# A change to a kernel

A Trainium2 kernel in Tile for eight cores. Each change is traced through the code before it is run; then its result is given, and at the end why.

## The inputs

From the reference program:

~~~python
kernel_name = 'mk_flamingo_gated_d1_seqx_r8_9073a9'
~~~

The reference program's inputs, by name, type and shape, before any split over the cores:

~~~text
x: bfloat16 [32, 64, 512]
ctx_4096: bfloat16 [32, 64, 512]
g_xattn: bfloat16 [1]
g_ffn: bfloat16 [1]
L0_xattn_Wq: bfloat16 [4096, 512]
L0_xattn_Wk: bfloat16 [1024, 512]
L0_xattn_Wv: bfloat16 [1024, 512]
L0_xattn_Wd: bfloat16 [512, 4096]
L0_ffn_gate_w: bfloat16 [1792, 512]
L0_ffn_gate_su: bfloat16 [1792, 4]
L0_ffn_gate_sv: bfloat16 [4, 512]
L0_ffn_up_w: bfloat16 [1792, 512]
L0_ffn_up_su: bfloat16 [1792, 4]
L0_ffn_up_sv: bfloat16 [4, 512]
L0_ffn_down_w: bfloat16 [512, 1792]
L0_ffn_down_su: bfloat16 [512, 4]
L0_ffn_down_sv: bfloat16 [4, 1792]
~~~

## The kernel

This version passes the check below.

~~~python
import numpy as np
import concourse.bass as bass
import concourse.tile as tile
from concourse import mybir
from concourse.masks import make_identity
from concourse.replica_groups import PhysicalAddress, get_dma_mask_from_physical, logical_to_physical_core_id
BF = mybir.dt.bfloat16
F32 = mybir.dt.float32
ALU = mybir.AluOpType
ACTF = mybir.ActivationFunctionType
AX = mybir.AxisListType
C8 = ("core_a", "core_b", "hbm")
C4 = ("core_a", "core_b")
def input_shard_spec():
    return {
        "x": (C8, None, None),
        "ctx_4096": (C8, None, None),
        "L0_xattn_Wq": (C8, None),
        "L0_xattn_Wk": (C8, None),
        "L0_xattn_Wv": (C8, None),
        "L0_xattn_Wd": (C8, None),
        "L0_ffn_gate_w": (C4, "hbm"),
        "L0_ffn_gate_su": (C4, None),
        "L0_ffn_gate_sv": (None, "hbm"),
        "L0_ffn_up_w": (C4, "hbm"),
        "L0_ffn_up_su": (C4, None),
        "L0_ffn_up_sv": (None, "hbm"),
        "L0_ffn_down_w": (C8, None),
        "L0_ffn_down_su": (C8, None),
    }
def kernel(tc, ins, outs):
    nc = tc.nc
    out = outs[0]
    PE, DVE, ACT, POOL, SP = nc.tensor, nc.vector, nc.scalar, nc.gpsimd, nc.sync
    scale = 128.0 ** -0.5
    def copy(eng, o, i):
        if eng is ACT:
            ACT.copy(o, i)
        else:
            eng.tensor_copy(o, i)
    with tc.sbuf_pool(name="sb", bufs=1) as sb, tc.psum_pool(name="ps", bufs=1) as ps:
        wqG = [sb.tile([128, 2, 8, 2, 256], BF, name=f"wqG{i}") for i in range(2)]
        wdG = sb.tile([128, 2, 8, 32, 32], BF, name="wdG")
        guG = sb.tile([128, 2, 8, 896], BF, name="guG")
        dG = sb.tile([128, 8, 896], BF, name="dG")
        pieces = [(0, 0, 512), (1, 0, 256), (1, 256, 512)]
        land = [sb.tile([128, 8, hi - lo], BF, name=f"land{i}") for i, (_, lo, hi) in enumerate(pieces)]
        kG_ = sb.tile([128, 4096], BF, name="kG", tag="big0")
        kG = [kG_[:, 1024 * a : 1024 * b].rearrange("p (r k c) -> p r k c", r=8, k=b - a) for a, b in ((0, 1), (1, 2), (2, 4))]
        vG = sb.tile([128, 2, 8, 2, 128], BF, name="vG", tag="big1")
        def mmps(name, dt=F32, n=512):
            return ps.tile([128, n], dt, name=name, tag="mm", bufs=3)
        def sps(name, dt=F32, n=512):
            return ps.tile([128, n], dt, name=name, tag="S", bufs=1)
        def tps(name, n=1024, dt=BF):
            return ps.tile([128, n], dt, name=name, tag="T", bufs=1)
        def avps(name, dt=F32, n=512):
            return ps.tile([128, n], dt, name=name, tag="AV", bufs=3)
        ET = mybir.EngineType
        with tc.manual_schedule(engines={ET.PE, ET.DVE, ET.Activation, ET.Pool}):
            warm = sb.tile([128, 512], BF, name="warm", tag="P", bufs=2)
            DVE.memset(warm[:], 0.0)
            wps = avps("wps")
            for _ in range(4):
                PE.matmul(wps[:], warm[:, 0:128], warm[:], start=True, stop=True)
            ident = sb.tile([128, 128], BF, name="ident")
            make_identity(nc, ident[:])
            wkv = sb.tile([128, 2, 512], BF, name="wkv", tag="rB", bufs=2)
            SP.dma_start(wkv[:, 0], ins["L0_xattn_Wk"][:, :])
            ctx = sb.tile([128, 2, 512], BF, name="ctx", tag="o2a")
            ACT.dma_start(ctx[:], ins["ctx_4096"].rearrange("(t b) s d -> (b s) t d", t=2))
            SP.dma_start(wkv[:, 1], ins["L0_xattn_Wv"][:, :])
            x = sb.tile([128, 2, 512], BF, name="x")
            SP.dma_start(x[:], ins["x"].rearrange("(t b) s d -> (b s) t d", t=2))
            sus = sb.tile([112, 2, 4, 4], BF, name="sus")
            ACT.dma_start(sus[:, 0], ins["L0_ffn_gate_su"].rearrange("(p t) r -> p t r", t=4))
            ACT.dma_start(sus[:, 1], ins["L0_ffn_up_su"].rearrange("(p t) r -> p t r", t=4))
            wq0 = sb.tile([128, 2, 512], BF, name="wq0")
            wq1 = sb.tile([128, 8, 128], BF, name="wq1")
            mask = sb.tile([128, 64], F32, name="mask")
            gg = sb.tile([1, 2], BF, name="gg")
            svs = sb.tile([128, 4, 32], BF, name="svs", tag="Pn", bufs=2)
            def load_sv(eng, j):
                eng.dma_start(
                    svs[32 * j : 32 * j + 4],
                    ins["L0_ffn_up_sv" if j > 1 else "L0_ffn_gate_sv"].rearrange("r (q k s) -> k r q s", q=4, k=2)[j % 2],
                )
            load_sv(POOL, 0)
            load_sv(POOL, 1)
            def load_small():
                DVE.memset(gg[:], 0.0)
                SP.dma_start(gg[:, 0:1], ins["g_xattn"].rearrange("(a b) -> a b", a=1))
                SP.dma_start(gg[:, 1:2], ins["g_ffn"].rearrange("(a b) -> a b", a=1))
            def load_wq1():
                DVE.memset(wq1[:, 0, 0:1], 0.0)
                for q in range(4):
                    SP.dma_start(
                        wq1[32 * q : 32 * q + 32],
                        ins["L0_xattn_Wq"][256:512, :].rearrange("(b r) (q f) -> q r b f", r=32, q=4)[q],
                    )
            eps = 1e-5
            mhalf = sb.tile([128, 1], F32, name="mhalf")
            DVE.memset(mhalf[:], -0.5)
            ones1 = sb.tile([1, 128], BF, name="ones1")
            DVE.memset(ones1[:], 1.0)
            dsu = sb.tile([128, 2, 32], BF, name="dsu")
            susx = sb.tile([112, 4, 128], BF, name="susx")
            DVE.memset(susx[:], 0.0)
            with tc.collective(
                replica_groups=[list(range(8))],
                shared_outs=[kG_[:], vG[:], wqG[0][:], wqG[1][:], wdG[:], guG[:], dG[:], *[t[:] for t in land]],
                sems=17,
            ) as cc:
                AG = "R p f -> S p R f"
                def gather(dst, src, k):
                    cc.remote_dma_broadcast_einops(dst, src, remote_sem=cc.sems[k], repeat=AG)
                    cc.wait_inc(cc.sems[k], 16, acquire=[dst])
                kvT = [sb.tile([128, 4, 128], BF, name=f"kvT{i}", tag="PT", bufs=2) for i in range(2)]
                def kv_turn(i, k0, k1, p):
                    for kt in range(k0, k1):
                        PE.transpose(
                            p[:, (kt - k0) * 128 : (kt - k0 + 1) * 128], wkv[:, i, kt * 128 : kt * 128 + 128], ident[:]
                        )
                    DVE.tensor_copy(kvT[i][:, k0:k1].rearrange("p a b -> p (a b)"), p[:, 0 : (k1 - k0) * 128])
                flat = "p r a b -> p r (a b)"
                ksend = ((0, 1, 4), (1, 2, 9), (2, 4, 13))
                kv_turn(0, 0, 1, avps("kTp0", BF, 512))
                DVE.memset(wq0[:, 0, 0:1], 0.0)
                SP.dma_start(wq0[:], ins["L0_xattn_Wq"][0:256, :].rearrange("(t p) i -> p t i", p=128))
                load_sv(SP, 2)
                load_sv(SP, 3)
                kv_turn(0, 1, 4, avps("kTp1", BF, 512))
                for i, (k0, k1, sem) in enumerate(ksend):
                    gather(
                        kG[i].rearrange(flat),
                        kvT[0][:, k0:k1].rearrange("p a b -> p (a b)"),
                        sem,
                    )
                wps2 = avps("wps2")
                PE.matmul(wps2[:], warm[:, 0:128], warm[:], start=True, stop=True)
                ctxT = sb.tile([128, 4, 256], BF, name="ctxT", tag="QT", bufs=2)
                for h, eng in ((0, DVE), (1, ACT)):
                    p = sps("ctxTp1", BF) if h else tps("ctxTp0", 512)
                    for kt in range(2):
                        for t in range(2):
                            PE.transpose(
                                p[:, kt * 256 + t * 128 : kt * 256 + (t + 1) * 128],
                                ctx[:, t, (2 * h + kt) * 128 : (2 * h + kt + 1) * 128],
                                ident[:],
                            )
                    copy(eng, ctxT[:, 2 * h : 2 * h + 2].rearrange("p a b -> p (a b)"), p[:])
                kv_turn(1, 0, 4, mmps("vTp", BF))
                for i in range(2):
                    gather(vG[:, i].rearrange(flat), kvT[1][:, 2 * i : 2 * i + 2].rearrange("p a b -> p (a b)"), (5, 16)[i])
                load_small()
                POOL.memset(mask[:], 0.0)
                for h in range(2):
                    m_ = mask[64 * h : 64 * h + 64, :]
                    POOL.affine_select(
                        out=m_, in_=m_, compare_op=ALU.is_ge, fill=-1e30, base=0, pattern=[[-1, 64]], channel_multiplier=1
                    )
                wqT_ = sb.tile([128, 2, 4, 256], BF, name="wqT", tag="o4a")
                wqT = [wqT_[:, i] for i in range(2)]
                def wq_send(i, half):
                    gather(
                        wqG[i][:, half].rearrange(flat),
                        wqT[i][:, 2 * half : 2 * half + 2].rearrange("p a b -> p (a b)"),
                        ((0, 10), (1, 12))[i][half],
                    )
                def wq_own0():
                    p = sps("wqTp", BF, 1024)
                    for kt in range(4):
                        for t in range(2):
                            PE.transpose(
                                p[:, (kt * 2 + t) * 128 : (kt * 2 + t + 1) * 128],
                                wq0[:, t, :].rearrange("p (j k) -> p k j", k=4)[:, kt],
                                ident[:],
                            )
                    copy(DVE, wqT[0].rearrange("p a b -> p (a b)"), p[:])
                    for half in range(2):
                        wq_send(0, half)
                def wq_own1(half):
                    ks = slice(2 * half, 2 * half + 2)
                    DVE.transpose(
                        wqT[1][:, ks].rearrange("p k (b r) -> p b k r", r=32),
                        wq1[:].rearrange("p b (s k) -> p b k s", k=4)[:, :, ks],
                    )
                    wq_send(1, half)
                wd = sb.tile([128, 2, 32, 32], BF, name="wd")
                gur = sb.tile([128, 2, 14, 64], BF, name="gur")
                dw = sb.tile([128, 2, 14, 32], BF, name="dw", tag="rB", bufs=2)
                dsv = sb.tile([64, 14, 32], BF, name="dsv")
                def load_wd(c):
                    POOL.memset(wd[:, c, 0, 0:1], 0.0)
                    for q in range(4):
                        SP.dma_start(
                            wd[32 * q : 32 * q + 32, c],
                            ins["L0_xattn_Wd"].rearrange("(c r) (h q s) -> c q r h s", c=2, q=4, s=32)[c, q],
                        )
                def load_small_down():
                    POOL.memset(dsu[:], 0.0)
                    POOL.memset(dsv[:, 0, 0:1], 0.0)
                    for q in range(4):
                        SP.dma_start(
                            dsu[32 * q : 32 * q + 32, :, 4 * q : 4 * q + 4],
                            ins["L0_ffn_down_su"].rearrange("(r c) k -> r c k", c=2),
                        )
                    for c in range(2):
                        for q in range(4):
                            SP.dma_start(
                                dsv[32 * c + 4 * q : 32 * c + 4 * q + 4],
                                ins["L0_ffn_down_sv"].rearrange("k (t q s) -> q k t s", q=4, s=32)[q],
                            )
                def load_ffn():
                    POOL.memset(gur[:, 0, 0, 0:1], 0.0)
                    POOL.memset(gur[:, 1, 0, 0:1], 0.0)
                    POOL.memset(dw[:, 0, 0, 0:1], 0.0)
                    for w in range(2):
                        for q in range(4):
                            SP.dma_start(
                                gur[32 * q : 32 * q + 32, w],
                                ins["L0_ffn_up_w" if w else "L0_ffn_gate_w"].rearrange(
                                    "(c r) (q f) -> q r c f", r=32, q=4
                                )[q],
                            )
                    for q in range(4):
                        SP.dma_start(
                            dw[32 * q : 32 * q + 32],
                            ins["L0_ffn_down_w"].rearrange("(r c) (t q s) -> q r c t s", c=2, q=4, s=32)[q],
                        )
                def wqW(hp, g, kt, h2):
                    c = slice(h2 * 128, h2 * 128 + 128)
                    return wqG[hp][:, kt // 2, g, kt % 2, c]
                def layernorm(src, parts, sfx):
                    st = sb.tile([128, 6], F32, name=f"st{sfx}", tag="st", bufs=2)
                    mv = sb.tile([128, 2], F32, name=f"mv{sfx}", tag="mv", bufs=2)
                    ve = sb.tile([128, 1], F32, name=f"ve{sfx}", tag="ve", bufs=2)
                    rs = sb.tile([128, 1], F32, name=f"rs{sfx}", tag="rs", bufs=2)
                    DVE.bn_stats(st[:], src)
                    DVE.bn_aggr(mv[:], st[:])
                    DVE.tensor_scalar(ve[:], mv[:, 1:2], eps, None, ALU.add)
                    POOL.tensor_tensor(rs[:], ve[:], mhalf[:], ALU.pow)
                    return lambda: [DVE.tensor_scalar(d, s, mv[:, 0:1], rs[:], ALU.subtract, ALU.mult) for d, s in parts]
                tg = sb.tile([128, 2], F32, name="tg")
                suT = sb.tile([128, 4, 112], BF, name="suT")
                dsuT = sb.tile([64, 128], BF, name="dsuT")
                gsc = sb.tile([128, 4, 448], F32, name="gsc")
                dsc = sb.tile([128, 2, 448], F32, name="dsc")
                def gates():
                    gp_ = sps("gp")
                    PE.matmul(gp_[:, 0:2], ones1[:], gg[:], start=True, stop=True)
                    ACT.activation(tg[:], gp_[:, 0:2], ACTF.Tanh)
                for w in range(2):
                    ACT.copy(
                        susx[:].rearrange("p t (w k c) -> p w t k c", w=2, k=2)[:, w, :, :, 0:4],
                        sus[:, w].unsqueeze(2).to_broadcast([112, 4, 2, 4]),
                    )
                def su_turn():
                    p = tps("suTp", 1024)
                    for t in range(4):
                        PE.transpose(p[:, t * 112 : t * 112 + 112], susx[:, t, :], ident[0:112, 0:112])
                    copy(ACT, suT[:].rearrange("p b c -> p (b c)"), p[:, 0:448])
                def scale_outers():
                    os_ = [tps("outer0", 512, F32), avps("outer1"), sps("outer2"), avps("outer3")]
                    for j in range(4):
                        r = slice(32 * j, 32 * j + 4)
                        PE.matmul(
                            os_[j][:, 0:448],
                            svs[r].rearrange("r q s -> r (q s)"),
                            suT[r].rearrange("r t p -> r p t"),
                            start=True,
                            stop=True,
                        )
                    return [lambda j=j: copy(ACT, gsc[:, j], os_[j][:, 0:448]) for j in (2, 0, 1, 3)]
                xn = sb.tile([128, 2, 512], BF, name="xn", tag="rB", bufs=2)
                ln = [
                    layernorm(
                        x[:, t],
                        [(xn[:, t].rearrange("p (k j) -> p k j", k=4), x[:, t].rearrange("p (j k) -> p k j", k=4))],
                        f"a{t}",
                    )
                    for t in range(2)
                ]
                for f in ln:
                    f()
                KT = sb.tile([128, 8, 256], BF, name="KT", tag="o4c")
                kp = [mmps(f"kp{gp}") if gp < 3 else avps("kp3") for gp in range(4)]
                for i, (k0, k1, _) in enumerate(ksend):
                    for gp in range(4):
                        for gi in range(2):
                            for kt in range(k0, k1):
                                PE.matmul(
                                    kp[gp][:, gi * 256 : gi * 256 + 256],
                                    kG[i][:, 2 * gp + gi, kt - k0, :],
                                    ctxT[:, kt, :],
                                    start=gi == 0 and kt == 0,
                                    stop=gi == 1 and kt == 3,
                                )
                        if k1 == 4:
                            if gp == 1:
                                gsc_copies = scale_outers()
                                for _ in range(2):
                                    gsc_copies.pop(0)()
                            copy(
                                DVE if gp % 2 else ACT,
                                KT[:, 2 * gp : 2 * gp + 2, :].rearrange("p a b -> p (a b)"),
                                kp[gp][:],
                            )
                    if k0 == 0:
                        su_turn()
                def turn_xn():
                    p = tps("xnTp")
                    for kt in range(4):
                        for t2 in range(2):
                            PE.transpose(
                                p[:, kt * 256 + t2 * 128 : kt * 256 + (t2 + 1) * 128],
                                xn[:, t2, kt * 128 : (kt + 1) * 128],
                                ident[:],
                            )
                    copy(DVE, xnT[:].rearrange("p a b -> p (a b)"), p[:])
                V = sb.tile([128, 2, 1024], BF, name="V", tag="o4e")
                xnT = sb.tile([128, 4, 256], BF, name="xnT", tag="o2a")
                wq_own0()
                load_wq1()
                load_wd(0)
                turn_xn()
                for _ in range(2):
                    gsc_copies.pop(0)()
                vp = [mmps(f"vp{i}") if i < 3 else avps("vp3") for i in range(4)]
                for i in range(2):
                    for t in range(2):
                        for c in range(2):
                            for kt in (2 * i, 2 * i + 1):
                                PE.matmul(
                                    vp[2 * t + c][:],
                                    ctxT[:, kt, t * 128 : t * 128 + 128],
                                    vG[:, i, 4 * c : 4 * c + 4, kt % 2, :],
                                    start=kt == 0,
                                    stop=kt == 3,
                                )
                            if i:
                                copy(ACT if c else DVE, V[:, t, c * 512 : c * 512 + 512], vp[2 * t + c][:])
                def down_turn():
                    p = mmps("dsuTp", BF, 128)
                    PE.transpose(p[0:64, :], dsu[:].rearrange("p c k -> p (c k)"), ident[:])
                    copy(ACT, dsuT[:], p[0:64, :])
                def down_scale():
                    os_ = [sps("douter0"), mmps("douter1")]
                    for c in range(2):
                        r = slice(32 * c, 32 * c + 16)
                        PE.matmul(os_[c][:, 0:448], dsuT[r, :], dsv[r], start=True, stop=True)
                    for c in range(2):
                        copy(ACT, dsc[:, c], os_[c][:, 0:448])
                wdT = sb.tile([128, 2, 32, 32], BF, name="wdT", tag="o4b")
                def wd_own(c, i):
                    hs = slice(16 * i, 16 * i + 16)
                    DVE.transpose(wdT[:, c, hs], wd[:, c, hs])
                def wd_send(i):
                    gather(
                        wdG[:, i].rearrange(flat),
                        wdT[:, i].rearrange("p a b -> p (a b)"),
                        14 if i else 2,
                    )
                    if i:
                        load_ffn()
                guT = sb.tile([128, 2, 2, 448], BF, name="guT")
                dT = sb.tile([128, 14, 64], BF, name="dT")
                def gu_turn(w):
                    DVE.transpose(
                        guT[:, w].rearrange("p k (c r) -> p c k r", r=32),
                        gur[:, w].rearrange("p c (k s) -> p c k s", k=2),
                    )
                def gu_scale(eng, w, k):
                    eng.tensor_tensor(guT[:, w, k], guT[:, w, k], gsc[:, 2 * w + k], ALU.mult)
                def gu_send(w):
                    gather(guG[:, w], guT[:, w].rearrange("p k c -> p (k c)"), 15 if w else 3)
                def dw_scale(eng):
                    d2 = dw[:].rearrange("p c t s -> p c (t s)")
                    eng.tensor_tensor(d2, d2, dsc[:], ALU.mult)
                def dw_turn():
                    for c in range(2):
                        DVE.transpose(dT[:].rearrange("p t (r c) -> p c t r", c=2)[:, c], dw[:, c])
                    gather(dG[:], dT[:].rearrange("p t o -> p (t o)"), 11)
                guV = [guG[:, w].rearrange("p (h b m) (k c) -> p h b m k c", h=2, b=2, k=2) for w in range(2)]
                dV = dG[:].rearrange("p r (t o) -> p t r o", t=14)
                def guW(w, kt, j, hh):
                    m, k = divmod(kt, 2)
                    if j == 3:
                        return strad[:, w, hh, m, k, :]
                    c = j * 128 - (448 if j > 3 else 0)
                    return guV[w][:, hh, j // 4, m, k, c : c + 128]
                attnT = [sb.tile([128, 4, 8, 2, 64], BF, name=f"attnT{i}", tag=f"big{i}") for i in range(2)]
                QTs, Ds, Ps, Pns, PTs = {}, {}, {}, {}, {}
                def q_mm(u, gi, p, kts):
                    hp, gp = divmod(u, 4)
                    for h2 in range(2):
                        for kt in kts:
                            PE.matmul(
                                p[:, h2 * 256 : h2 * 256 + 256],
                                wqW(hp, 2 * gp + gi, kt, h2),
                                xnT[:, kt, :],
                                start=h2 == 0 and kt == 0,
                                stop=h2 == 1 and kt == 3,
                            )
                early = {}
                def q_proj(u, gi):
                    if gi == 0:
                        QTs[u] = sb.tile([128, 2, 4, 2, 64], BF, name="QT", tag="QT", bufs=2)
                    if (u, gi) in early:
                        p = early.pop((u, gi))
                        q_mm(u, gi, p, (2, 3))
                    else:
                        p = mmps("qp")
                        q_mm(u, gi, p, range(4))
                    return lambda: copy(
                        ACT,
                        QTs[u][:, gi].rearrange("p t h q -> p h t q"),
                        p[:].rearrange("p (h t q) -> p h t q", h=2, t=4),
                    )
                def scores(u):
                    gp = u % 4
                    QT = QTs.pop(u)
                    S = sps("S")
                    for gi in range(2):
                        for tt in range(2):
                            for bb in range(2):
                                c = (gi * 4 + tt * 2 + bb) * 64
                                tk = tt * 128 + bb * 64
                                PE.matmul(
                                    S[:, c : c + 64],
                                    QT[:, gi, tt * 2 + bb].rearrange("p h q -> p (h q)"),
                                    KT[:, 2 * gp + gi, tk : tk + 64],
                                    start=True,
                                    stop=True,
                                )
                    S3 = S[:].rearrange("p (a k) -> p a k", k=64)
                    D = sb.tile([128, 8, 64], F32, name="D", tag="D", bufs=2)
                    DVE.tensor_tensor(D[:], S3, mask[:].unsqueeze(1).to_broadcast([128, 8, 64]), ALU.add)
                    mx = sb.tile([128, 8], F32, name="mx", tag="mx", bufs=2)
                    DVE.tensor_reduce(mx[:], D[:], AX.X, ALU.max)
                    POOL.tensor_tensor(D[:], D[:], mx[:].unsqueeze(2).to_broadcast([128, 8, 64]), ALU.subtract)
                    Ds[u] = D
                def exps(u):
                    P = sb.tile([128, 8, 64], BF, name="P", tag="P", bufs=2)
                    ACT.activation(P[:], Ds.pop(u)[:], ACTF.Exp, scale=scale)
                    Ps[u] = P
                def norms(u):
                    P = Ps.pop(u)
                    sm = sb.tile([128, 8], F32, name="sm", tag="sm", bufs=2)
                    DVE.tensor_reduce(sm[:], P[:], AX.X, ALU.add)
                    rc = sb.tile([128, 8], F32, name="rc", tag="rc", bufs=2)
                    DVE.reciprocal(rc[:], sm[:])
                    Pn = sb.tile([128, 8, 64], BF, name="Pn", tag="Pn", bufs=2)
                    POOL.tensor_tensor(Pn[:], P[:], rc[:].unsqueeze(2).to_broadcast([128, 8, 64]), ALU.mult)
                    Pns[u] = Pn
                def turn(u):
                    Pn = Pns.pop(u)
                    pt = tps("pt", 512)
                    for a in range(4):
                        PE.transpose(
                            pt[:, a * 128 : a * 128 + 128],
                            Pn[:, 2 * a : 2 * a + 2, :].rearrange("p a k -> p (a k)"),
                            ident[:],
                        )
                    PT = sb.tile([128, 4, 128], BF, name="PT", tag="PT", bufs=2)
                    copy(ACT, PT[:].rearrange("p a b -> p (a b)"), pt[:])
                    PTs[u] = PT
                def av_mm(*us):
                    avs = []
                    for i, u in enumerate(us):
                        gp = u % 4
                        PT = PTs.pop(u)
                        av = [mmps("avm") if i and bb else avps(f"av{bb}") for bb in range(2)]
                        avs.append(av)
                        for gi in range(2):
                            for tt in range(2):
                                for bb in range(2):
                                    a = gi * 2 + tt
                                    g = 2 * gp + gi
                                    r = slice(64 * bb, 64 * bb + 64)
                                    PE.matmul(
                                        av[bb][:, a * 128 : a * 128 + 128],
                                        V[r, tt, g * 128 : g * 128 + 128],
                                        PT[r, a, :],
                                        start=True,
                                        stop=True,
                                    )
                    def copies(*engs):
                        for i, eng in enumerate(engs):
                            if eng is None:
                                continue
                            u, bb = us[i // 2], i % 2
                            hp, gp = divmod(u, 4)
                            copy(eng, attnT[hp][:, gp, :, bb, :], avs[i // 2][bb][:].rearrange("p (a q) -> p a q", q=64))
                    return copies
                late = {0: gates, 6: down_turn}
                prep = {
                    1: ([], [lambda: wd_own(0, 0)]),
                    2: ([lambda: wd_own(0, 1), lambda: wd_send(0)], []),
                    4: ([], [lambda: wd_own(1, 0)]),
                    5: ([lambda: wd_own(1, 1), lambda: wd_send(1)], []),
                }
                for v, gi in ((0, 0), (0, 1), (1, 0), (1, 1), (2, 0)):
                    early[v, gi] = avps("qp") if v + gi > 1 else mmps("qp")
                    q_mm(v, gi, early[v, gi], (0, 1))
                for half in range(2):
                    wq_own1(half)
                load_wd(1)
                load_small_down()
                for u in range(8):
                    ev = q_proj(u, 0)
                    if u in prep:
                        for f in prep[u][0]:
                            f()
                    ev()
                    if u >= 4:
                        turn(u - 4)
                    if u >= 2:
                        exps(u - 2)
                    if u >= 1:
                        scores(u - 1)
                    if u >= 2:
                        norms(u - 2)
                    q_proj(u, 1)()
                    if u in (5, 7):
                        av_copies = av_mm(u - 5, u - 4)
                        if u == 5:
                            av_copies(DVE, ACT, DVE, ACT)
                    if u in prep:
                        for f in prep[u][1]:
                            f()
                    if u in late:
                        late[u]()
                x1 = sb.tile([128, 2, 512], F32, name="x1", tag="o4a")
                acc = [mmps(f"acc{tt}") for tt in range(2)]
                def wd_mm(tt, *us, halves=(None,)):
                    for c in halves:
                        for u in us:
                            hp, gp = divmod(u, 4)
                            for gi in range(2):
                                for h2 in range(2):
                                    h = 4 * (2 * gp + gi) + 2 * hp + h2
                                    o_, w_ = acc[tt][:], wdG[:, :, :, h, :].rearrange("p c r o -> p r c o")
                                    if c is not None:
                                        o_ = o_.rearrange("p (r c o) -> p c r o", r=8, c=2)[:, c]
                                        w_ = wdG[:, c, :, h, :]
                                    PE.matmul(
                                        o_,
                                        attnT[hp][:, gp, gi * 4 + tt * 2 + h2].rearrange("p b q -> p (b q)"),
                                        w_,
                                        start=u == 0 and gi == 0 and h2 == 0 and not c,
                                        stop=u == 7 and gi == 1 and h2 == 1,
                                    )
                def res_norm(tt):
                    DVE.scalar_tensor_tensor(x1[:, tt], acc[tt][:], tg[:, 0:1], x[:, tt], ALU.mult, ALU.add)
                    x1n = sb.tile([128, 512], BF, name="x1n", tag="P", bufs=2)
                    views = [
                        (
                            x1n[:, h : h + 256].rearrange("p (k q s) -> p q k s", q=4, k=2),
                            x1[:, tt, h : h + 256].rearrange("p (q k s) -> p q k s", q=4, k=2),
                        )
                        for h in (0, 256)
                    ]
                    layernorm(x1[:, tt], views, f"b{tt}")()
                    return x1n
                def turn_norm(x1n):
                    p = tps("x1nTp", 512)
                    for kt in range(4):
                        PE.transpose(p[:, kt * 128 : kt * 128 + 128], x1n[:, kt * 128 : kt * 128 + 128], ident[:])
                    t_ = sb.tile([128, 4, 128], BF, name="x1nT", tag="PT", bufs=2)
                    copy(ACT, t_[:].rearrange("p a b -> p (a b)"), p[:])
                    return t_
                av_copies(ACT, DVE)
                wd_mm(0, 0, halves=(0,))
                scores(7)
                turn(4)
                exps(6)
                wd_mm(0, 1, halves=(0,))
                norms(6)
                av_copies(None, None, ACT, DVE)
                wd_mm(0, 0, halves=(1,))
                turn(5)
                exps(7)
                wd_mm(0, 1, halves=(1,))
                av_copies = av_mm(4, 5)
                norms(7)
                av_copies(ACT, ACT, DVE, DVE)
                gu_turn(0)
                gu_scale(POOL, 0, 0)
                gu_scale(POOL, 0, 1)
                gu_send(0)
                gu_turn(1)
                gu_scale(DVE, 1, 0)
                gu_scale(DVE, 1, 1)
                gu_send(1)
                wd_mm(0, 2)
                turn(6)
                wd_mm(0, 3)
                down_scale()
                dw_scale(POOL)
                wd_mm(0, 4)
                turn(7)
                wd_mm(0, 5)
                av_copies = av_mm(6, 7)
                av_copies(ACT, DVE, ACT, DVE)
                dw_turn()
                wd_mm(1, 0, 1)
                wd_mm(0, 6, 7)
                n0 = res_norm(0)
                wd_mm(1, 2, 3, 4, 5)
                x1nT = [turn_norm(n0)]
                wd_mm(1, 6, 7)
                n1 = res_norm(1)
                strad = sb.tile([128, 2, 2, 2, 2, 128], BF, name="strad", tag="o4e")
                for w in range(2):
                    for hh in range(2):
                        for b in range(2):
                            c0 = 0 if b else 384
                            POOL.tensor_copy(
                                strad[:, w, hh, :, :, 64 * b : 64 * b + 64], guV[w][:, hh, b, :, :, c0 : c0 + 64]
                            )
                y = sb.tile([128, 2, 512], BF, name="y", tag="o2a")
                order = [0, 1, 2, 3, 4, 5, 8, 9, 10, 11, 12, 13, 6, 7]
                hT = [sb.tile([128, 14, 128], BF, name=f"hT{tt}", tag="o4c" if tt else "o4b") for tt in range(2)]
                o = out.rearrange("(r t b) s d -> t (b s) r d", r=8, t=2)
                def glu(tt, gr):
                    ms = order[4 * gr : 4 * gr + 4]
                    n = len(ms)
                    pg = mmps("pg")
                    pu = avps("pu")
                    for w, pp in ((0, pg), (1, pu)):
                        for mi, m in enumerate(ms):
                            b, hh = divmod(m, 2)
                            for kt in range(4):
                                PE.matmul(
                                    pp[:, mi * 128 : mi * 128 + 128],
                                    guW(w, kt, b, hh),
                                    x1nT[tt][:, kt, :],
                                    start=kt == 0,
                                    stop=kt == 3,
                                )
                    sg = sb.tile([128, 512], F32, name="sg", tag="D", bufs=2)
                    ACT.activation(sg[:, 0 : n * 128], pg[:, 0 : n * 128], ACTF.Silu)
                    DVE.tensor_tensor(
                        hT[tt][:, 4 * gr : 4 * gr + n, :].rearrange("p a b -> p (a b)"),
                        sg[:, 0 : n * 128],
                        pu[:, 0 : n * 128],
                        ALU.mult,
                    )
                def down(tt, lo, hi):
                    w = hi - lo
                    pd = avps("pd")
                    for i, m in enumerate(order):
                        j, hh = divmod(m, 2)
                        PE.matmul(
                            pd[:, 0:w], hT[tt][:, i, :], dV[:, 7 * hh + j, lo // 64 : hi // 64], start=i == 0, stop=i == 13
                        )
                    DVE.scalar_tensor_tensor(y[:, tt, lo:hi], pd[:, 0:w], tg[:, 1:2], x1[:, tt, lo:hi], ALU.mult, ALU.add)
                glu(0, 0)
                glu(0, 1)
                x1nT.append(turn_norm(n1))
                glu(0, 2)
                glu(0, 3)
                glu(1, 0)
                down(*pieces[0])
                glu(1, 1)
                glu(1, 2)
                glu(1, 3)
                for pc in pieces[1:]:
                    down(*pc)
                for arm in tc.SwitchCoreId([ET.Pool, ET.SP], n=512):
                    rank = arm.logical % 8
                    root = logical_to_physical_core_id((arm.logical - rank) % 128, arm.node_id_4, trn_type="TRN2")
                    to = PhysicalAddress.from_phys(root)
                    def engines(core):
                        phys = logical_to_physical_core_id(
                            (arm.logical - rank + core) % 128, arm.node_id_4, trn_type="TRN2"
                        )
                        return get_dma_mask_from_physical(phys, root)
                    total = sum(engines(c).bit_count() for c in range(8))
                    for i, (tt, lo, hi) in enumerate(pieces):
                        cc.remote_dma(
                            land[i][:, rank, :],
                            y[:, tt, lo:hi],
                            remote_sem=cc.sems[6 + i],
                            pid=to.pnc,
                            routing_id=to.rid,
                            dma_engine_mask=engines(rank),
                        )
                    if rank == 0:
                        for i, (tt, lo, hi) in enumerate(pieces):
                            cc.wait_inc(cc.sems[6 + i], total, acquire=[land[i][:]])
                            SP.dma_start(o[tt][:, :, lo:hi], land[i][:])
~~~

## The check

Each version is built for the chip and then run in the instruction-level simulator with its race detector on. The run must end, and the outputs must be finite and agree with the reference within bounds. A version can fail by a data race, a semaphore race, a deadlock, NaN or inf, wrong values, a read of memory that it has not written, or a refusal by the build. The simulator fills memory that was never written with NaN and refuses most reads of bytes that still belong to an earlier tile. Tile gives a tile its slot at its first write; tiles of one tag take their slots in the order in which the code first writes them, while other ready work may be reordered; a deadlock over slots is found when the kernel is built. The race detector takes semaphore waits and drains, with what follows from them, as order. Queue order serves between TensorE's matmuls and transposes, except in the row-tile case below; on another engine it does not order a compute instruction's write after an earlier compute instruction's read, whatever the distance. It also counts as data races, when nothing orders them, two engines on one PSUM bank and 32-partition quadrant, reads included; two matmuls from different row tiles of one tiling mode into one bank and quadrant; and two Pool instructions in which different Q7 cores both read or both write the same 16 partitions, the cores being counted from each operand's start partition. A wait on an engine's compute instruction covers its earlier compute instructions. Most reads of SBUF or PSUM bytes last written under another tensor's name are refused, padding included.

## Change 1, to the kernel above

~~~diff
--- before.py
+++ after.py
@@ -39,7 +39,7 @@
         else:
             eng.tensor_copy(o, i)
     with tc.sbuf_pool(name="sb", bufs=1) as sb, tc.psum_pool(name="ps", bufs=1) as ps:
-        wqG = [sb.tile([128, 2, 8, 2, 256], BF, name=f"wqG{i}") for i in range(2)]
+        wqG = [sb.tile([128, 2, 8, 4 * i or 2, 128 if i else 256], BF, name=f"wqG{i}") for i in range(2)]
         wdG = sb.tile([128, 2, 8, 32, 32], BF, name="wdG")
         guG = sb.tile([128, 2, 8, 896], BF, name="guG")
         dG = sb.tile([128, 8, 896], BF, name="dG")
@@ -76,7 +76,14 @@
             ACT.dma_start(sus[:, 0], ins["L0_ffn_gate_su"].rearrange("(p t) r -> p t r", t=4))
             ACT.dma_start(sus[:, 1], ins["L0_ffn_up_su"].rearrange("(p t) r -> p t r", t=4))
             wq0 = sb.tile([128, 2, 512], BF, name="wq0")
-            wq1 = sb.tile([128, 8, 128], BF, name="wq1")
+            wq1 = sb.tile([128, 2, 4, 128], BF, name="wq1")
+            def load_wq1(t):
+                (POOL if t else DVE).memset(wq1[:, t, 0, 0:1], 0.0)
+                for q in range(4):
+                    SP.dma_start(
+                        wq1[32 * q : 32 * q + 32, t],
+                        ins["L0_xattn_Wq"].rearrange("(t b r) (q f) -> t q r b f", b=4, r=32, q=4)[2 + t, q],
+                    )
             mask = sb.tile([128, 64], F32, name="mask")
             gg = sb.tile([1, 2], BF, name="gg")
             svs = sb.tile([128, 4, 32], BF, name="svs", tag="Pn", bufs=2)
@@ -88,16 +95,10 @@
             load_sv(POOL, 0)
             load_sv(POOL, 1)
             def load_small():
+                load_wq1(0)
                 DVE.memset(gg[:], 0.0)
                 SP.dma_start(gg[:, 0:1], ins["g_xattn"].rearrange("(a b) -> a b", a=1))
                 SP.dma_start(gg[:, 1:2], ins["g_ffn"].rearrange("(a b) -> a b", a=1))
-            def load_wq1():
-                DVE.memset(wq1[:, 0, 0:1], 0.0)
-                for q in range(4):
-                    SP.dma_start(
-                        wq1[32 * q : 32 * q + 32],
-                        ins["L0_xattn_Wq"][256:512, :].rearrange("(b r) (q f) -> q r b f", r=32, q=4)[q],
-                    )
             eps = 1e-5
             mhalf = sb.tile([128, 1], F32, name="mhalf")
             DVE.memset(mhalf[:], -0.5)
@@ -159,14 +160,9 @@
                     POOL.affine_select(
                         out=m_, in_=m_, compare_op=ALU.is_ge, fill=-1e30, base=0, pattern=[[-1, 64]], channel_multiplier=1
                     )
-                wqT_ = sb.tile([128, 2, 4, 256], BF, name="wqT", tag="o4a")
-                wqT = [wqT_[:, i] for i in range(2)]
-                def wq_send(i, half):
-                    gather(
-                        wqG[i][:, half].rearrange(flat),
-                        wqT[i][:, 2 * half : 2 * half + 2].rearrange("p a b -> p (a b)"),
-                        ((0, 10), (1, 12))[i][half],
-                    )
+                wqT_ = sb.tile([128, 2, 1024], BF, name="wqT", tag="o4a")
+                wqT0 = wqT_[:, 0].rearrange("p (k c) -> p k c", k=4)
+                wqT1 = wqT_[:, 1].rearrange("p (t k c) -> p t k c", t=2, k=4)
                 def wq_own0():
                     p = sps("wqTp", BF, 1024)
                     for kt in range(4):
@@ -176,16 +172,19 @@
                                 wq0[:, t, :].rearrange("p (j k) -> p k j", k=4)[:, kt],
                                 ident[:],
                             )
-                    copy(DVE, wqT[0].rearrange("p a b -> p (a b)"), p[:])
+                    copy(DVE, wqT0.rearrange("p a b -> p (a b)"), p[:])
                     for half in range(2):
-                        wq_send(0, half)
-                def wq_own1(half):
-                    ks = slice(2 * half, 2 * half + 2)
+                        gather(
+                            wqG[0][:, half].rearrange(flat),
+                            wqT0[:, 2 * half : 2 * half + 2].rearrange("p a b -> p (a b)"),
+                            10 if half else 0,
+                        )
+                def wq_own1(t):
                     DVE.transpose(
-                        wqT[1][:, ks].rearrange("p k (b r) -> p b k r", r=32),
-                        wq1[:].rearrange("p b (s k) -> p b k s", k=4)[:, :, ks],
-                    )
-                    wq_send(1, half)
+                        wqT1[:, t].rearrange("p k (b r) -> p b k r", r=32),
+                        wq1[:, t].rearrange("p b (s k) -> p b k s", k=4),
+                    )
+                    gather(wqG[1][:, t].rearrange(flat), wqT1[:, t].rearrange("p a b -> p (a b)"), 12 if t else 1)
                 wd = sb.tile([128, 2, 32, 32], BF, name="wd")
                 gur = sb.tile([128, 2, 14, 64], BF, name="gur")
                 dw = sb.tile([128, 2, 14, 32], BF, name="dw", tag="rB", bufs=2)
@@ -229,8 +228,10 @@
                             ins["L0_ffn_down_w"].rearrange("(r c) (t q s) -> q r c t s", c=2, q=4, s=32)[q],
                         )
                 def wqW(hp, g, kt, h2):
+                    if hp:
+                        return wqG[1][:, h2, g, kt]
                     c = slice(h2 * 128, h2 * 128 + 128)
-                    return wqG[hp][:, kt // 2, g, kt % 2, c]
+                    return wqG[0][:, kt // 2, g, kt % 2, c]
                 def layernorm(src, parts, sfx):
                     st = sb.tile([128, 6], F32, name=f"st{sfx}", tag="st", bufs=2)
                     mv = sb.tile([128, 2], F32, name=f"mv{sfx}", tag="mv", bufs=2)
@@ -321,8 +322,7 @@
                 V = sb.tile([128, 2, 1024], BF, name="V", tag="o4e")
                 xnT = sb.tile([128, 4, 256], BF, name="xnT", tag="o2a")
                 wq_own0()
-                load_wq1()
-                load_wd(0)
+                load_wq1(1)
                 turn_xn()
                 for _ in range(2):
                     gsc_copies.pop(0)()
@@ -495,17 +495,17 @@
                     return copies
                 late = {0: gates, 6: down_turn}
                 prep = {
-                    1: ([], [lambda: wd_own(0, 0)]),
-                    2: ([lambda: wd_own(0, 1), lambda: wd_send(0)], []),
-                    4: ([], [lambda: wd_own(1, 0)]),
-                    5: ([lambda: wd_own(1, 1), lambda: wd_send(1)], []),
+                    4: ([lambda: wd_own(0, 0)], [lambda: wd_own(0, 1)]),
+                    5: ([lambda: wd_send(0)], [lambda: wd_own(1, 0)]),
+                    6: ([lambda: wd_own(1, 1), lambda: wd_send(1)], []),
                 }
                 for v, gi in ((0, 0), (0, 1), (1, 0), (1, 1), (2, 0)):
                     early[v, gi] = avps("qp") if v + gi > 1 else mmps("qp")
                     q_mm(v, gi, early[v, gi], (0, 1))
-                for half in range(2):
-                    wq_own1(half)
-                load_wd(1)
+                for t in range(2):
+                    wq_own1(t)
+                for c in range(2):
+                    load_wd(c)
                 load_small_down()
                 for u in range(8):
                     ev = q_proj(u, 0)
~~~

### Trace

1. The hunks, in order.
   - `wqG[1]` becomes `[128, 2, 8, 4, 128]`; `wqG[0]` is unchanged.
   - `wq1` becomes `[128, 2, 4, 128]`, and its load is split into `load_wq1(t)`, with a DVE or Pool memset and four SP loads per half.
   - `load_small` now starts with `load_wq1(0)`.
   - `wqT` is split into `wqT0` and `wqT1`, and `wq_own1(t)` transposes and gathers by row half, on semaphores 1 and 12.
   - `wqW` gets an hp=1 branch.
   - `load_wd(0)` moves behind `wq_own1`, and `load_wq1(1)` takes its place.
   - `prep` moves the `wd` work from trips 1, 2, 4, 5 to trips 4, 5, 6.

2. Shapes and bytes. `4 * i or 2` parses as `(4 * i) or 2`, which is 2 for i=0 and 4 for i=1. `wqG[1]` holds 2·8·4·128 = 8192 elements per partition, and the old 2·8·2·256 is also 8192. `wq1` holds 2·4·128 = 1024, as 8·128 did. `wqT_` is 2·1024 elements, or 4096 bytes, equal to the old 2·4·256 and to `x1`, which shares `o4a`. No space moves.

3. The load. The old slice `[256:512, :]` and `wq0` from rows 0:256 give a shard of 512 rows by 512 columns. `(t b r)` with b=4, r=32 gives t=4, and `[2 + t, q]` selects rows 256+128t+32b+r and columns 128q+f. For t=0, q=0 the rows are 256..383; for t=1, q=3 they are 384..511 with columns 384..511. Source and destination are both `[32, 4, 128]`. All 32-partition groups q=0..3 are covered for each t, so every byte of `wq1` is written by a load before a transpose reads it.

4. Does a dummy memset race with the loads, or overwrite loaded data? `memset(wq1[:, t, 0, 0:1], 0.0)` covers 128 partitions and overlaps all four loads of the same t, so Tile makes each load wait for it. The other half starts at element 512 and does not overlap. Pool writing SBUF is legal, and the operand is bf16 at an even byte address. The new Pool memset stands where the `load_wd(0)` memset stood, after the layernorm Pool operations, and starts at partition 0 as they do. Its neighbours therefore use the same core for each partition, and they name other bytes. This closes.

5. The transpose. The output `wqT1[:, t].rearrange("p k (b r) -> p b k r", r=32)` is `[128, 4, 4, 32]`; the input `wq1[:, t]` viewed as `p b k s` is `[128, 4, 4, 32]`. The Trainium skill states that the VectorE transpose works on separate 32×32 blocks. With those blocks, output partition 32q+s, plane k, column 32b+r receives `wq1[32q+r, t, b, 4s+k]`, which is Wq row 256+128t+32b+r, column 128q+4s+k = 4(32q+s)+k. First block: t=0, b=0, k=0, q=0 reads columns 0, 4, ..., 124. Last: t=1, b=3, k=3, q=3 reads columns 387, ..., 511. `xn` is stored as `p (j k) -> p k j`, so `xnT[:, kt]` on partition j holds column 4j+kt. The two agree.

6. The consumer. The old weight at (h2, kt) was columns 128·h2..128·h2+127 of plane kt, that is rows 256+128·h2+c. The new `wqG[1][:, h2, g, kt]` is `[128, 128]` with t=h2 and the same rows. Trip u=4, gi=0 reads g=0; u=5, gi=1 reads g=3; u=7, gi=1 reads g=7. The `early` calls cover only u=0, 1, 2, so hp=0 and the unchanged branch.

7. The gather. The destination `wqG[1][:, t].rearrange(flat)` is `[128, 8, 512]`, and the source is `[128, 512]`. Both are whole contiguous halves. `wait_inc(..., 16, acquire=[dst])` uses semaphore 1 for t=0 and 12 for t=1. The full list is kG 4, 9, 13; vG 5, 16; wq 0, 10, 1, 12; wd 2, 14; gu 3, 15; dG 11; landing 6, 7, 8: all seventeen once each. Can a matmul read before arrival? Each read falls inside one acquired half, so h2=0 depends on semaphore 1 and h2=1 on semaphore 12. The second transpose writes elements 512..1023 of `wqT1` while the first gather may still read 0..511, which are disjoint bytes.

8. The order of `wd`. Trip 4 runs `wd_own(0, 0)` before `ev()` and `wd_own(0, 1)` at its end; trip 5 starts with `wd_send(0)` and ends with `wd_own(1, 0)`; trip 6 runs `wd_own(1, 1)` and then `wd_send(1)`. Each send therefore follows both head halves 0:16 and 16:32. Semaphores 2 and 14 keep their code order on all cores. The first reader, `wd_mm(0, 0, halves=(0,))`, stands after the loop and reads only `wdG[:, 0]`.

9. Could the moved loads make a cycle? The queue chain is: `wq1` memsets, `wq1` loads, the two transposes, their gathers, the `wd` memsets, the `wd` loads, `wd_own` from trip 4. SP issues `wq1` loads before `wd` loads in the code, and nothing early in the chain needs a later member. Even if a `wait_inc` holds an engine, every core has its matching send earlier in the same order.

10. Slots reached by `load_ffn`, now in trip 6. `dw` is the third tile of `rB` after `wkv` and `xn`. It takes the slot of `wkv`, whose last readers are the transposes in `kv_turn(1, 0, 4, ...)`, long before. `gur` has its own tag. `gu_turn(0)` and `dw_scale` come after the loop. `wdT` is still written first in `o4b`, before `hT[0]` in `glu`. `down_turn` in trip 6 reads `dsu`, whose load did not move.

11. No fault was met in any step. The riskiest new access is the PE read `wqG[1][:, h2, g, kt]`, whose layout was changed on the sending and reading sides together; it is closed by `gather(wqG[1][:, t].rearrange(flat), ...)` with its acquire and by the row mapping of steps 5 and 6. The second risk is the later `wd` chain, closed by the order of `prep`. The forecast is a pass.

Verdict before the run: it passes the check (chance of passing: 91 in 100).

### Result

The version passed the check.

## Why change 1 passed

A near version was refused by the build:

~~~text
ValueError: Not enough space for pool "sb" with 209.71875 kb per partition, max_allocated=0 in MemoryType.SB. There was 207.8740234375 kb per partition left
Pool allocated at kernel.py:48
~~~

From that version to this one:

~~~diff
--- before.py
+++ after.py
@@ -161,6 +161,7 @@
                         out=m_, in_=m_, compare_op=ALU.is_ge, fill=-1e30, base=0, pattern=[[-1, 64]], channel_multiplier=1
                     )
-                wqT0 = sb.tile([128, 4, 256], BF, name="wqT0", tag="o4a")
-                wqT1 = sb.tile([128, 2, 4, 128], BF, name="wqT1")
+                wqT_ = sb.tile([128, 2, 1024], BF, name="wqT", tag="o4a")
+                wqT0 = wqT_[:, 0].rearrange("p (k c) -> p k c", k=4)
+                wqT1 = wqT_[:, 1].rearrange("p (t k c) -> p t k c", t=2, k=4)
                 def wq_own0():
                     p = sps("wqTp", BF, 1024)
@@ -172,5 +173,5 @@
                                 ident[:],
                             )
-                    copy(DVE, wqT0[:].rearrange("p a b -> p (a b)"), p[:])
+                    copy(DVE, wqT0.rearrange("p a b -> p (a b)"), p[:])
                     for half in range(2):
                         gather(
~~~

The new layout for the second half of Wq holds because sender and reader change together. `wq_own1` gathers by row half `t`, `wqG[1]` has the matching shape, and `wqW` returns `wqG[1][:, h2, g, kt]`, so `h2` picks the same 128 rows that slicing `c` picked before. Each half is covered by the acquire of its own gather, on semaphore 1 or 12.

The closest place was space. `wqT_ = sb.tile([128, 2, 1024], BF, name="wqT", tag="o4a")` is 4096 bytes per partition. `x1` under the same tag is also 2·512·4 = 4096 bytes, so the transposed weights cost nothing beyond that slot.

The near version kept only `wqT0`, 2048 bytes, in `o4a`. The slot stays 4096 bytes because a tag is sized to its largest tile (the Tile rule). `wqT1` under its own name added 2·4·128·2 = 2048 bytes, 2 kb. The message gives 209.71875 kb wanted and 207.8740234375 kb left. Taking 2 kb off gives 207.71875 kb, which fits with 159 bytes to spare. The message names the pool, not the tile; `wqT1` is the source, since the two versions differ only in the printed lines, and these add no other tile.

On a chip. No chip run of this version is shown, and a pass in the simulator leaves that open.

The trace in hindsight. Step 2 decided the point that the near version failed: it set the 4096 bytes of `wqT_` against the old tile and against `x1` in `o4a`, and found that no space moves. It compared sizes and did not total the pool, which equal sizes allow. Steps 5 to 7 closed the values and arrival through the row map and the two acquired halves. The pass settles, for the simulator, the later `wd` order of step 8 and the cycle question of step 9. Step 9 allowed for a `wait_inc` that holds an engine; by default it holds none, so that doubt was not needed.

To carry over. When a staging tile that shares a tag with an equally large tile is split, check whether the part moved to its own name adds bytes while the shared slot stays at its old size.
